# A change to a kernel

A Trainium2 kernel in Tile. Each change is traced through the code before it is run; then its result is given, and at the end why.

## The inputs

From the reference program:

~~~python
kernel_name = 'mk_conv_attn_hybrid_d2_conv_nchw96_e6d9df'
~~~

The reference program's inputs, by name, type and shape:

~~~text
x: float32 [8, 96, 64, 64]
L0_conv_norm_w: float32 [96]
L0_conv_norm_b: float32 [96]
L0_conv_in_proj_w: float32 [384, 96]
L0_conv_in_proj_b: float32 [384]
L0_conv_conv_w: float32 [192, 1, 3, 3]
L0_conv_conv_b: float32 [192]
L0_conv_x_proj_w: float32 [4, 38, 192]
L0_conv_dt_proj_w: float32 [4, 192, 6]
L0_conv_dt_proj_b: float32 [4, 192]
L0_conv_A_log: float32 [4, 192, 16]
L0_conv_Ds: float32 [4, 192]
L0_conv_out_norm_w: float32 [192]
L0_conv_out_norm_b: float32 [192]
L0_conv_out_proj_w: float32 [96, 192]
L0_conv_out_proj_b: float32 [96]
L1_attn_Wqkv: float32 [96, 288]
L1_attn_bqkv: float32 [288]
L1_attn_Wff: float32 [96, 96]
L1_attn_bff: float32 [96]
L1_ffn_W1: float32 [384, 96]
L1_ffn_b1: float32 [384]
L1_ffn_W2: float32 [96, 384]
L1_ffn_b2: float32 [96]
~~~

## The kernel

This version passes the check below. Parts that the changes do not touch are left out, as marked.

~~~python
from contextlib import ExitStack
import numpy as np
import concourse.bass as bass
import concourse.tile as tile
from concourse import mybir
from concourse._compat import with_exitstack
from concourse.masks import make_identity
F32 = mybir.dt.float32
F16 = mybir.dt.float16
BF16 = mybir.dt.bfloat16
F8 = mybir.dt.float8e5
AF = mybir.ActivationFunctionType
ALU = mybir.AluOpType
PSUM = bass.MemoryType.PSUM
DRAM = bass.MemoryType.DRAM
DIM = 96
DI = 192
NS = 16
RK = 6
KD = 4
HH = 64
L = HH * HH
F = 512
# ... lines 24 to 30 stand in the diff
    nc = tc.nc
    x, out = a["x"], a["out"]
    npair = x.shape[0] // 2
    const = ctx.enter_context(tc.tile_pool(name="const", bufs=1))
    dram = ctx.enter_context(tc.tile_pool(name="scratch", bufs=2, space=DRAM))
    def load(name, shape, dtype=F32, part=None):
        t = const.tile(shape, dtype, name=f"c_{name}")
        nc.sync.dma_start(t if part is None else t[part], a[name])
        return t
    nc.scalar.preload_act_table_set(LOGEXP)
    ident = const.tile([128, 128], F32, name="ident")
    make_identity(nc, ident)
    eps5 = const.tile([128, 1], F32, name="eps5")
    nc.vector.memset(eps5, 1e-5)
    gmat = load("gmat", [DIM, DIM])
# ... lines 46 to 75 stand in the diff
    b2q = const.tile([DIM, 1], F32, name="b2q")
    with tc.tile_pool(name="wprep", bufs=1) as wp:
        w1 = wp.tile([DIM, HID], F32, name="w1")
        nc.sync.dma_start(w1, a["w1T"])
        nc.vector.tensor_copy(w1q, w1, saturate=False)
        w2 = wp.tile([128, 3, DIM], F32, name="w2")
        nc.sync.dma_start(w2, a["w2T"])
        nc.vector.tensor_copy(w2q, w2, saturate=False)
        b1 = wp.tile([128, 3], F32, name="b1")
        nc.sync.dma_start(b1, a["b1"])
        b18 = wp.tile([128, 3], F8, name="b18")
        nc.vector.tensor_copy(b18, b1, saturate=False)
        nc.vector.tensor_copy(b1q, b18)
        b2 = wp.tile([DIM, 1], F32, name="b2")
        nc.sync.dma_start(b2, a["b2"])
        b28 = wp.tile([DIM, 1], F8, name="b28")
        nc.vector.tensor_copy(b28, b2, saturate=False)
        nc.vector.tensor_copy(b2q, b28)
    def half(T):
        return 1 if T == 2 else 0
    def front(pair, xi, zs, ybuf):
        with ExitStack() as st:
            p1 = st.enter_context(tc.tile_pool(name="p1", bufs=1))
            tmp = st.enter_context(tc.tile_pool(name="p1t", bufs=2))
            ps = st.enter_context(tc.tile_pool(name="p1ps", bufs=4, space=PSUM))
            diag = p1.tile([128, 2, 9, 128], F32, name="diag")
            for j in range(2):
                for t in range(9):
                    nc.vector.tensor_scalar(
                        diag[:, j, t, :], ident, convw[:, j, t : t + 1], None, ALU.mult
                    )
            pad = [t.rearrange("p (h w) -> p h w", w=HH + 2) for t in ybuf]
            for t in ybuf:
                nc.gpsimd.memset(t, 0.0)
            xts = []
            for b in range(2):
                xt = p1.tile([DIM, L], F32, name="xt", bufs=2)
# ... lines 113 to 115 left out
                for c in range(NCH):
                    nc.vector.bn_stats(bst[:, c, :], xt[:, bass.ts(c, F)])
                mv = tmp.tile([DIM, 2], F32, name="mv")
                nc.vector.bn_aggr(mv, bst.rearrange("p c s -> p (c s)"))
                gps = ps.tile([128, F], F32, name="gps", tag="ps")
                nc.tensor.matmul(gps[:DIM, 0:1], gmat, mv[:, 0:1], start=True, stop=True)
                gm = tmp.tile([DIM, 1], F32, name="gm")
                nc.vector.tensor_copy(gm, gps[:DIM, 0:1])
                gd = tmp.tile([DIM, 1], F32, name="gd")
                nc.vector.tensor_tensor(gd, mv[:, 0:1], gm, ALU.subtract)
                gv = tmp.tile([DIM, 1], F32, name="gv")
                nc.vector.scalar_tensor_tensor(gv, gd, gd, mv[:, 1:2], ALU.mult, ALU.add)
                vps = ps.tile([128, F], F32, name="vps", tag="ps")
                nc.tensor.matmul(vps[:DIM, 0:1], gmat, gv, start=True, stop=True)
                gr = tmp.tile([DIM, 1], F32, name="gr")
                nc.scalar.activation(gr, vps[:DIM, 0:1], AF.Ln, bias=eps5[:DIM])
                nc.scalar.activation(gr, gr, AF.Exp, scale=-0.5)
                nc.vector.tensor_scalar(xt, xt, gm, gr, ALU.subtract, ALU.mult)
                for c in range(NCH):
                    cs = bass.ts(c, F)
                    cps = ps.tile([128, F], F32, name="cps", tag="ps")
                    nc.tensor.matmul(cps[:DIM], c96, xt[:, cs], start=True, stop=True)
                    sq = tmp.tile([DIM, F], F32, name="sq")
                    nc.scalar.activation(sq, cps[:DIM], AF.Square)
                    vp = ps.tile([128, F], F32, name="vp", tag="ps")
                    nc.tensor.matmul(vp[:DIM], j96, sq, start=True, stop=True)
                    rs = tmp.tile([DIM, F], F32, name="rs")
                    nc.scalar.activation(rs, vp[:DIM], AF.Ln, bias=eps5[:DIM])
                    nc.scalar.activation(rs, rs, AF.Exp, scale=-0.5)
                    nc.vector.tensor_tensor(xt[:, cs], cps[:DIM], rs, ALU.mult)
                    nc.vector.tensor_scalar(xt[:, cs], xt[:, cs], nw, nb, ALU.mult, ALU.add)
            for b in range(2):
                xt = xts[b]
                lo = slice(64 * b, 64 * b + 64)
# ... lines 150 to 184 stand in the diff
                    pc = ps.tile([128, F], F32, name="pc", tag="ps")
                    for t in range(9):
                        dy, dx = divmod(t, 3)
                        nc.tensor.matmul(
                            pc, diag[:, half(T), t, :],
# ... lines 190 to 393 stand in the diff
            big = st.enter_context(tc.tile_pool(name="tb", bufs=1))
            tmp = st.enter_context(tc.tile_pool(name="tt", bufs=3))
            ps = st.enter_context(tc.tile_pool(name="tps", bufs=6, space=PSUM))
            psm = st.enter_context(tc.tile_pool(name="tpm", bufs=1, space=PSUM))
            def bank(name):
                return ps.tile([128, F], F32, name=name, tag="ps")
            def norm(src, dst, **kw):
                cp = bank("ncp")
                nc.tensor.matmul(cp[:DIM], c96, src, start=True, stop=True)
                sq = tmp.tile([DIM, F], F32, name="nsq")
                nc.scalar.activation(sq, cp[:DIM], AF.Square)
                vp = bank("nvp")
                nc.tensor.matmul(vp[:DIM], j96, sq, start=True, stop=True)
                rs = tmp.tile([DIM, F], F32, name="nrs")
                nc.scalar.activation(rs, vp[:DIM], AF.Ln, bias=eps5[:DIM])
                nc.scalar.activation(rs, rs, AF.Exp, scale=-0.5)
                nc.vector.tensor_tensor(dst, cp[:DIM], rs, ALU.mult, **kw)
            tn = [big.tile([DIM + 1, L], F32, name=f"tn{b}") for b in range(2)]
            for b in range(2):
                nc.gpsimd.memset(tn[b][DIM : DIM + 1], 1.0)
            pm = [psm.tile([128, F], F32, name=f"pm{b}", tag=f"pm{b}") for b in range(2)]
            nblk = L // 128
            for c in range(NCH):
                for b in range(2):
                    norm(t1[b][:, bass.ts(c, F)], tn[b][0:DIM, bass.ts(c, F)])
                for b in range(2):
                    for i in range(2 * c, 2 * c + 2):
                        pk = bank("pk")
                        for j in range(2):
                            nc.tensor.matmul(
                                pk[:, j * 2 * DIM : (j + 1) * 2 * DIM],
                                tn[b][:, bass.ts(2 * i + j, 128)], wkv, start=True, stop=True,
# ... lines 426 to 451 left out
            def ffn(b, c):
                cs = bass.ts(c, F)
                pa = bank("pa")
                nc.tensor.matmul(pa[:DIM], hm[b], tn[b][:, cs], start=True, stop=True)
                t2 = tmp.tile([DIM, F], F32, name="t2")
                nc.vector.tensor_tensor(t2, t1[b][:, cs], pa[:DIM], ALU.add)
                tq = tmp.tile([DIM, F], F8, name="tq")
                norm(t2, tq, saturate=False)
                yield
                hq = tmp.tile([128, 3, F], F8, name="hq")
                for m in range(3):
                    p1 = bank("pf1")
                    nc.tensor.matmul(p1, w1q[:, bass.ts(m, 128)], tq, start=True, stop=True)
                    h16 = tmp.tile([128, F], F16, name="h16")
                    nc.scalar.activation(h16, p1, AF.Copy)
                    nc.vector.tensor_scalar(h16, h16, b1q[:, m : m + 1], 0.0, ALU.add, ALU.max)
                    nc.vector.tensor_copy(hq[:, m], h16, saturate=False)
                yield
                p2 = bank("pf2")
                for m in range(3):
                    nc.tensor.matmul(
                        p2[:DIM], w2q[:, m], hq[:, m], start=(m == 0), stop=(m == 2)
                    )
                y16 = tmp.tile([DIM, F], F16, name="y16")
                nc.scalar.activation(y16, p2[:DIM], AF.Copy)
                nc.vector.tensor_scalar(y16, y16, b2q, None, ALU.add)
                ot = tmp.tile([DIM, F], F32, name="ot")
                nc.gpsimd.tensor_tensor(ot, t2, y16, ALU.add)
                nc.sync.dma_start(out[2 * pair + b, :, cs], ot)
            going = []
            work = [(b, c) for c in range(NCH) for b in range(2)]
            for i in range(len(work) + 2):
                if i < len(work):
# ... lines 485 to 504 stand in the diff
        return np.ascontiguousarray(
            np.stack([v[:128], np.concatenate([v[128:], v[128:]])], axis=1)
        )
    d = {}
    x = np.asarray(i["x"], f)
    d["x"] = np.ascontiguousarray(x.reshape(x.shape[0], DIM, L))
    d["nw"] = np.asarray(i["L0_conv_norm_w"], f).reshape(DIM, 1)
# ... lines 512 to 548 stand in the diff
    waug = np.concatenate([wqkv, bqkv[None]], axis=0)
    d["wkv"] = np.ascontiguousarray(waug[:, DIM:])
    d["wqT"] = np.ascontiguousarray(waug[:, :DIM].T)
    d["wff"] = np.asarray(i["L1_attn_Wff"], f)
    d["bff"] = np.asarray(i["L1_attn_bff"], f).reshape(1, DIM)
    d["w1T"] = np.ascontiguousarray(np.asarray(i["L1_ffn_W1"], f).T)
    d["b1"] = np.ascontiguousarray(np.asarray(i["L1_ffn_b1"], f).reshape(3, 128).T)
    d["w2T"] = np.ascontiguousarray(
        np.asarray(i["L1_ffn_W2"], f).T.reshape(3, 128, DIM).transpose(1, 0, 2)
    )
    d["b2"] = np.asarray(i["L1_ffn_b2"], f).reshape(DIM, 1)
    e = np.arange(DIM)
    d["gmat"] = ((e[:, None] // 3 == e[None] // 3) / 3.0).astype(f)
# ... lines 562 to 585 stand in the diff
    import concourse.tile as _tile
    from concourse import mybir as _mybir
    from concourse.bass_utils import run_bass_kernel_spmd as _run
    arrays = {f"in_{n}_dram": v for n, v in _lay_out(inputs).items()}
    shape = tuple(inputs["x"].shape)
    nc = _bacc.Bacc("TRN2", target_bir_lowering=False, num_devices=1)
    aps = {}
    for n, v in arrays.items():
        t = nc.dram_tensor(n, v.shape, _mybir.dt.from_np(v.dtype), kind="ExternalInput")
        aps[n[3:-5]] = t.ap()
    o = nc.dram_tensor("out_0_dram", (shape[0], DIM, L), F32, kind="ExternalOutput")
    aps["out"] = o.ap()
    with _tile.TileContext(nc) as tc:
        vss_attn_ffn(tc, aps)
    r = _run(nc, [arrays], core_ids=[0])
    return r.results[0]["out_0_dram"].reshape(shape)
~~~

## The check

Each version is built for the chip and then run in the instruction-level simulator with its race detector on. The run must end, and the outputs must be finite and agree with the reference within bounds. A version can fail by a data race, a semaphore race, a deadlock, NaN or inf, wrong values, a read of memory that it has not written, or a refusal by the build. The simulator fills memory that was never written with NaN and refuses most reads of bytes that still belong to an earlier tile. Tile gives a tile its slot at its first write; tiles of one tag take their slots in the order in which the code first writes them, while other ready work may be reordered; a deadlock over slots is found when the kernel is built. The race detector takes semaphore waits and drains, with what follows from them, as order. Queue order serves between TensorE's matmuls and transposes, except in the row-tile case below; on another engine it does not order a compute instruction's write after an earlier compute instruction's read, whatever the distance. It also counts as data races, when nothing orders them, two engines on one PSUM bank and 32-partition quadrant, reads included; two matmuls from different row tiles of one tiling mode into one bank and quadrant; and two Pool instructions in which different Q7 cores both read or both write the same 16 partitions, the cores being counted from each operand's start partition. A wait on an engine's compute instruction covers its earlier compute instructions. Most reads of SBUF or PSUM bytes last written under another tensor's name are refused, padding included.

## Change 1, to the kernel above

~~~diff
--- before.py
+++ after.py
@@ -24,7 +24,13 @@
 NCH = L // F
 ROWS = F // HH
 HID = 384
-HG = 4
+TC = 128
+NT = L // TC
+NR = 4
+NI = 12
+SEG = TC + 1
+W6 = 6 * SEG
+HQ = TC // 4
 LOGEXP = "natural_log_exp_and_others"
 @with_exitstack
 def vss_attn_ffn(ctx: ExitStack, tc: tile.TileContext, a: dict):
@@ -46,30 +52,40 @@
     c96 = load("c96", [DIM, DIM])
     j96 = load("j96", [DIM, DIM])
     hmask = load("hmask", [DIM, DIM])
-    c192 = load("c192", [128, 6, 128])
-    j192 = load("j192", [128, 6, 128])
-    sel = load("sel", [128, 3, NS, 128], BF16)
+    c192 = load("c192", [DIM, 2, DIM])
+    j192 = load("j192", [DIM, DIM])
     nw = load("nw", [DIM, 1])
     nb = load("nb", [DIM, 1])
     winT = load("winT", [DIM, 2 * DI])
-    inb = load("inb", [128, 2, 2])
+    inb = load("inb", [128, 2])
+    inz = load("inz", [DIM, 2])
     convw = load("convw", [128, 2, 9])
     convb = load("convb", [128, 2])
     dtb = load("dtb", [128, KD, 2])
-    ds = load("ds", [128, 2, KD])
-    onw = load("onw", [128, 2])
-    onb = load("onb", [128, 2])
-    woT = load("woT", [128, 2, DIM])
+    xw = load("xw", [128, KD, 3, 76])
+    dtw = const.tile([128, KD, 3, 128], F32, name="dtw")
+    nc.sync.dma_start(dtw[64:76], a["dtw"])
+    ds = load("ds", [DIM, 2, KD])
+    onw = load("onw", [DIM, 2])
+    onb = load("onb", [DIM, 2])
+    woT = load("woT", [DIM, 2, DIM])
     outb = load("outb", [DIM, 1])
     wkv = load("wkv", [DIM + 1, 2 * DIM])
     wqT = load("wqT", [DIM, DIM + 1])
     wff = load("wff", [DIM, DIM])
     bff = load("bff", [DIM + 1, DIM], part=slice(DIM, DIM + 1))
-    amat = load("alog", [128, KD, 2, NS])
-    nc.scalar.activation(amat, amat, AF.Exp)
-    nc.vector.tensor_scalar(amat, amat, -1.0, None, ALU.mult)
-    dsum = const.tile([128, 2], F32, name="dsum")
+    dsum = const.tile([DIM, 2], F32, name="dsum")
     nc.vector.tensor_reduce(dsum, ds, mybir.AxisListType.X, ALU.add)
+    awd = dram.tile([KD, 128, 16 * 128], F32, name="awd", bufs=1)
+    with tc.tile_pool(name="aprep", bufs=2) as wp:
+        amask = wp.tile([128, 16 * 128], F32, name="amask", bufs=1)
+        nc.sync.dma_start(amask, a["amask"])
+        for k in range(KD):
+            aw = wp.tile([128, 16 * 128], F32, name="awp")
+            nc.sync.dma_start(aw, a["alog"][k])
+            nc.scalar.activation(aw, aw, AF.Exp)
+            nc.vector.tensor_tensor(aw, aw, amask, ALU.mult)
+            nc.sync.dma_start(awd[k], aw)
     w1q = const.tile([DIM, HID], F8, name="w1q")
     w2q = const.tile([128, 3, DIM], F8, name="w2q")
     b1q = const.tile([128, 3], F32, name="b1q")
@@ -150,35 +166,31 @@
                 for c in range(NCH):
                     cs = bass.ts(c, F)
                     r0 = c * ROWS
-                    for j in range(2):
-                        pm = ps.tile([128, F], F32, name="pm", tag="ps")
+                    pm = ps.tile([128, F], F32, name="pm", tag="ps")
+                    nc.tensor.matmul(pm, winT[:, 0:128], xt[:, cs], start=True, stop=True)
+                    pl = ps.tile([128, F], F32, name="pl", tag="ps")
+                    nc.tensor.matmul(pl[lo], winT[:, 128:DI], xt[:, cs], start=True, stop=True)
+                    nc.scalar.activation(
+                        pad[b][:, r0 + 1 : r0 + 1 + ROWS, 1 : HH + 1],
+                        pm.rearrange("p (h w) -> p h w", w=HH),
+                        AF.Identity, bias=inb[:, 0:1],
+                    )
+                    nc.scalar.activation(
+                        pad[2][lo, r0 + 1 : r0 + 1 + ROWS, 1 : HH + 1],
+                        pl[lo].rearrange("p (h w) -> p h w", w=HH),
+                        AF.Identity, bias=inb[lo, 1:2],
+                    )
+                    zt = tmp.tile([DIM, 2, F], F32, name="zt")
+                    for g in range(2):
+                        pz = ps.tile([128, F], F32, name="pz", tag="ps")
                         nc.tensor.matmul(
-                            pm, winT[:, j * DI : j * DI + 128], xt[:, cs], start=True, stop=True
-                        )
-                        pl = ps.tile([128, F], F32, name="pl", tag="ps")
-                        nc.tensor.matmul(
-                            pl[lo], winT[:, j * DI + 128 : (j + 1) * DI], xt[:, cs],
+                            pz[:DIM], winT[:, DI + g * DIM : DI + (g + 1) * DIM], xt[:, cs],
                             start=True, stop=True,
                         )
-                        if j == 0:
-                            nc.scalar.activation(
-                                pad[b][:, r0 + 1 : r0 + 1 + ROWS, 1 : HH + 1],
-                                pm.rearrange("p (h w) -> p h w", w=HH),
-                                AF.Identity, bias=inb[:, 0, 0:1],
-                            )
-                            nc.scalar.activation(
-                                pad[2][lo, r0 + 1 : r0 + 1 + ROWS, 1 : HH + 1],
-                                pl[lo].rearrange("p (h w) -> p h w", w=HH),
-                                AF.Identity, bias=inb[lo, 0, 1:2],
-                            )
-                        else:
-                            zt = tmp.tile([128, 2, F], F32, name="zt")
-                            nc.scalar.activation(zt[:, 0], pm, AF.Silu, bias=inb[:, 1, 0:1])
-                            nc.scalar.activation(
-                                zt[lo, 1], pl[lo], AF.Silu, bias=inb[lo, 1, 1:2]
-                            )
-                            nc.sync.dma_start(zs[b, :, cs], zt[:, 0])
-                            nc.sync.dma_start(zs[2, lo, cs], zt[lo, 1])
+                        nc.scalar.activation(
+                            zt[:, g], pz[:DIM], AF.Silu, bias=inz[:, g : g + 1]
+                        )
+                    nc.sync.dma_start(zs[b, :, :, cs].rearrange("g p l -> p g l"), zt)
             for T in range(3):
                 for c in range(NCH):
                     r0 = c * ROWS
@@ -190,204 +202,308 @@
                             pad[T][:, r0 + dy : r0 + dy + ROWS, dx : dx + HH],
                             start=(t == 0), stop=(t == 8),
                         )
-                    silu = nc.scalar.activation(
+                    nc.scalar.activation(
                         xi[T][:, bass.ts(c, F)], pc, AF.Silu, bias=convb[:, half(T) : half(T) + 1]
                     )
-            with tc.issue_after(silu.ins):
-                nc.scalar.preload_act_table_set(LOGEXP)
-    def scan(xi, y):
+    def spread(dst, T, src):
+        if T < 2:
+            nc.sync.dma_start(dst(DI * T, 128), src)
+        else:
+            for b in range(2):
+                nc.sync.dma_start(dst(DI * b + 128, 64), src[64 * b : 64 * b + 64])
+    def prepare(xi, us, dl, du, bs, cs_):
         with ExitStack() as st:
-            wk = st.enter_context(tc.tile_pool(name="wk", bufs=2))
-            pr = st.enter_context(tc.tile_pool(name="pr", bufs=1))
-            wt = st.enter_context(tc.tile_pool(name="wt", bufs=3))
-            psb = st.enter_context(tc.tile_pool(name="psb", bufs=3, space=PSUM))
-            psc = st.enter_context(tc.tile_pool(name="psc", bufs=2, space=PSUM))
-            psy = st.enter_context(tc.tile_pool(name="psy", bufs=2, space=PSUM))
-            psm = st.enter_context(tc.tile_pool(name="psm", bufs=1, space=PSUM))
-            def view(t, k, c):
-                if k % 2 == 0:
-                    return t[:, bass.ts(c, F)].rearrange("p (h w) -> p h w", w=HH)
-                return t.rearrange("p (h w) -> p w h", w=HH)[:, bass.ts(c, ROWS), :]
-            def rows(t):
-                return t.rearrange("p (h w) -> p h w", w=HH)
+            tmp = st.enter_context(tc.tile_pool(name="p2", bufs=3))
+            ps = st.enter_context(tc.tile_pool(name="p2ps", bufs=3, space=PSUM))
+            pd = st.enter_context(tc.tile_pool(name="p2pd", bufs=4, space=PSUM))
+            for T in range(3):
+                spread(lambda o, n: us[o : o + n], T, xi[T])
+            dlv = dl.rearrange("k c s r i t -> k c (s r i) t")
+            duv = du.rearrange("k c s r i t -> k c (s r i) t")
+            for o in range(2):
+                for c in range(NCH):
+                    cs = bass.ts(c, F)
+                    if o == 0:
+                        u = [t[:, cs] for t in xi]
+                    else:
+                        u = []
+                        for T in range(3):
+                            ut = tmp.tile([128, F], F32, name=f"u{T}", bufs=2)
+                            nc.gpsimd.tensor_copy(
+                                ut.rearrange("p (w h) -> p w h", h=HH),
+                                xi[T].rearrange("p (h w) -> p w h", w=HH)[:, bass.ts(c, ROWS), :],
+                            )
+                            u.append(ut)
+                    for k in (o, o + 2):
+                        pt = ps.tile([128, F], F32, name="pt")
+                        for T in range(3):
+                            nc.tensor.matmul(
+                                pt[:76], xw[:, k, T], u[T], start=(T == 0), stop=(T == 2)
+                            )
+                        S = tmp.tile([128, F], F32, name="S")
+                        nc.scalar.activation(S[:76], pt[:76], AF.Copy)
+                        nc.sync.dma_start(bs[k, :, cs], S[0:32])
+                        nc.sync.dma_start(cs_[k, :, cs], S[32:64])
+                        for T in range(3):
+                            pq = pd.tile([128, F], F32, name="pq")
+                            nc.tensor.matmul(
+                                pq, dtw[64:76, k, T], S[64:76], start=True, stop=True
+                            )
+                            d = tmp.tile([128, F], F32, name="delta")
+                            nc.scalar.activation(
+                                d, pq, AF.Softplus, bias=dtb[:, k, half(T) : half(T) + 1]
+                            )
+                            q = tmp.tile([128, F], F32, name="du")
+                            nc.vector.tensor_tensor(q, d, u[T], ALU.mult)
+                            j = slice(c * F // TC, (c + 1) * F // TC)
+                            for v, t in ((dlv, d), (duv, q)):
+                                spread(
+                                    lambda o, n: v[k, j, o : o + n].rearrange("j p t -> p j t"),
+                                    T, t.rearrange("p (j t) -> p j t", t=TC),
+                                )
+            nc.scalar.preload_act_table_set(LOGEXP)
+    def scan(dl, du, bs, cs_, ys):
+        with ExitStack() as st:
+            st.enter_context(tc.manual_schedule())
+            one = st.enter_context(tc.tile_pool(name="s1", bufs=1))
+            wk = st.enter_context(tc.tile_pool(name="s2", bufs=2))
+            ring = st.enter_context(tc.tile_pool(name="s4", bufs=4))
+            pp = st.enter_context(tc.tile_pool(name="sps", bufs=1, space=PSUM))
+            da = [pp.tile([128, 2 * F], F32, name=f"da{i}") for i in range(3)]
+            yp = [pp.tile([128, F], F32, name=f"yp{i}") for i in range(2)]
+            cw = [one.tile([128, 8, TC], F32, name=f"cw{i}") for i in range(3)]
+            for t in da + yp:
+                nc.vector.memset(t, 0.0)
+            for t in cw:
+                nc.vector.memset(t, 0.0)
             steps = []
             for k in range(KD):
-                order = range(NCH) if k < 2 else range(NCH - 1, -1, -1)
+                order = range(NT) if k < 2 else range(NT - 1, -1, -1)
                 steps += [(k, c, i == 0) for i, c in enumerate(order)]
-            xw, dtw, S, dts, delta, du = {}, {}, {}, {}, {}, {}
-            def weights(k):
-                xw[k] = wk.tile([128, 2, 3, 128], F32, name="xw")
-                nc.sync.dma_start(xw[k], a["xw"][k])
-                dtw[k] = wk.tile([128, 3, 128], F32, name="dtw")
-                nc.sync.dma_start(dtw[k][32:44], a["dtw"][k])
-            def project(s, g):
+            N = len(steps)
+            aw, dm, bt, dut, dbu, hs, yev = {}, {}, {}, {}, {}, {}, {}
+            def load(s):
+                if s >= N:
+                    return
+                k, c, first = steps[s]
+                ts = bass.ts(c, TC)
+                if first:
+                    aw[k] = wk.tile([128, 16, 128], F32, name="aw")
+                    nc.sync.dma_start(aw[k], awd[k].rearrange("p (i m) -> p i m", m=128))
+                dm[s] = wk.tile([128, 4, TC], F32, name="dm")
+                v = dl[k, c].rearrange("s r (q e) t -> q (s r) e t", q=4)
+                nc.sync.dma_start(
+                    dm[s][:, 0:3].rearrange("p e t -> p (e t)"),
+                    v.rearrange("q p e t -> q p (e t)"),
+                )
+                for q in (0, 2):
+                    nc.sync.dma_start(dm[s][32 * q : 32 * q + 32, 3], v[q + 1, :, 0])
+                bt[s] = wk.tile([128, TC], F32, name="bt")
+                for b in range(2):
+                    nc.sync.dma_start(
+                        bt[s][64 * b : 64 * b + 64],
+                        bs[k, NS * b : NS * b + NS, ts].unsqueeze(0).to_broadcast([4, NS, TC]),
+                    )
+                for m in range(8):
+                    b = m // 4
+                    nc.sync.dma_start(
+                        cw[s % 3][NS * m : NS * m + NS, m, :], cs_[k, NS * b : NS * b + NS, ts]
+                    )
+            def fetch(g):
+                if g >= 4 * N:
+                    return
+                k, c, _ = steps[g // 4]
+                dut[g] = ring.tile([128, NI, TC], F32, name="dut")
+                nc.sync.dma_start(
+                    dut[g],
+                    du[k, c, :, g % 4].rearrange("s i t -> s (i t)").unsqueeze(1)
+                    .to_broadcast([8, NS, NI * TC]),
+                )
+            def segs(t, back):
+                o = 1 if back else 0
+                return t[:, o : o + NI * SEG].rearrange("p (i u) -> p i u", u=SEG)
+            def times(t):
+                return t[:, 0 : NI * SEG].rearrange("p (i u) -> p i u", u=SEG)[:, :, 1:]
+            def drive(g):
+                if g >= 4 * N:
+                    return
+                s, r = divmod(g, 4)
+                k, c, first = steps[s]
+                back = k >= 2
+                t = wk.tile([128, NI * SEG + 1], F32, name="dbu")
+                start = segs(t, back)[:, :, TC if back else 0]
+                if first:
+                    nc.gpsimd.memset(start, 0.0)
+                else:
+                    nc.gpsimd.tensor_copy(
+                        start, times(hs[s - 1][:, :, r])[:, :, 0 if back else TC - 1]
+                    )
+                nc.gpsimd.tensor_tensor(
+                    times(t), dut.pop(g),
+                    bt[s].unsqueeze(1).to_broadcast([128, NI, TC]), ALU.mult,
+                )
+                dbu[g] = t
+            def decay(p):
+                if p >= 8 * N:
+                    return
+                s, v = divmod(p, 8)
+                r, hf = divmod(v, 2)
+                k = steps[s][0]
+                t = da[p % 3]
+                cut = F - 3 * SEG - 1
+                for e, u, x0, x1 in (
+                    (0, 0, 0, TC), (4, 1, 0, TC), (1, 0, 0, TC), (5, 1, 0, TC), (2, 0, 0, TC),
+                    (3, 1, cut, TC), (3, 0, 0, cut),
+                ):
+                    q, ii = 2 * hf + u, e - 3 * u
+                    lo = e * SEG + 1
+                    nc.tensor.matmul(
+                        t[:, lo + x0 : lo + x1], aw[k][32 * q : 32 * q + 32, 4 * ii + r, :],
+                        dm[s][32 * q : 32 * q + 32, ii, x0:x1], start=True, stop=True,
+                    )
+                e = t[:, 0:W6].rearrange("p (i u) -> p i u", u=SEG)[:, :, 1:]
+                nc.scalar.activation(e, e, AF.Exp)
+            def run(p):
+                s, v = divmod(p, 8)
+                r, hf = divmod(v, 2)
+                if v == 0:
+                    hs[s] = wk.tile([128, NI * SEG + 1, NR], F32, name="h")
+                o = 1 if steps[s][0] >= 2 else 0
+                d = slice(None, None, -1) if o else slice(None)
+                w = slice(W6 * hf + o, W6 * hf + o + W6)
+                nc.vector.tensor_tensor_scan(
+                    hs[s][:, w, r][:, d], da[p % 3][:, o : o + W6][:, d],
+                    dbu[4 * s + r][:, w][:, d], 0.0, ALU.mult, ALU.add,
+                )
+            def sums(s, f):
+                if f == 0:
+                    yev[s] = wk.tile([128, HQ, 48], F32, name="yev")
+                h = hs[s][:, 1:, :].rearrange("p (i u) r -> p i u r", u=SEG)
+                y = yp[f % 2]
+                for j in range(8):
+                    for q in range(4):
+                        t = HQ * q + 8 * f + j
+                        nc.tensor.matmul(
+                            y[32 * q : 32 * q + 8, 48 * j : 48 * j + 48]
+                            .rearrange("p (r i) -> p i r", r=NR),
+                            cw[s % 3][:, :, t], h[:, :, t, :], start=True, stop=True,
+                        )
+                nc.scalar.activation(
+                    yev[s][:, 8 * f : 8 * f + 8, :].rearrange("p j e -> p (j e)"),
+                    y[:, 0 : 8 * 48], AF.Copy,
+                )
+            def store(s):
                 k, c, _ = steps[s]
-                if g == 0:
-                    S[s] = pr.tile([128, 2, F], BF16, name="S", bufs=2)
-                pt = psm.tile([128, F], F32, name="pt", tag="m")
-                for T in range(3):
-                    nc.tensor.matmul(
-                        pt, xw[k][:, g, T, :], view(xi[T], k, c), start=(T == 0), stop=(T == 2)
-                    )
-                Sg = S[s][:, g]
-                nc.scalar.activation(Sg, pt, AF.Copy)
-                R = pr.tile([128, F], F32, name="R")
-                nc.vector.tensor_tensor(R[64:128], pt[64:128], Sg[64:128], ALU.subtract)
-                if g == 0:
-                    dts[s] = pr.tile([128, F], F32, name="dts")
-                    nc.scalar.activation(dts[s][32:44], pt[32:44], AF.Copy)
-                nc.vector.tensor_copy(Sg[64:128], R[64:128])
-                nc.gpsimd.tensor_tensor(Sg[96:128], R[96:128], Sg[96:128], ALU.subtract)
-            def step_size(s, T):
-                k, c, _ = steps[s]
-                pt = psm.tile([128, F], F32, name="ptd", tag="m")
-                nc.tensor.matmul(
-                    pt, dtw[k][32:44, T, :], dts[s][32:44], start=True, stop=True
-                )
-                bias = dtb[:, k, half(T) : half(T) + 1]
-                r = pr.tile([128, F], F32, name="r")
-                nc.scalar.activation(r, pt, AF.Relu, bias=bias)
-                e = pr.tile([128, F], F32, name="e")
-                nc.scalar.activation(e, pt, AF.Abs, bias=bias)
-                nc.scalar.activation(e, e, AF.Exp, scale=-1.0)
-                u = pr.tile([128, F], F32, name="u")
-                nc.scalar.activation(u, e, AF.Identity, bias=1.0)
-                d = pr.tile([128, F], F32, name="delta", bufs=2)
-                nc.scalar.activation(d, u, AF.Ln)
-                nc.vector.scalar_tensor_tensor(u, u, -1.0, e, ALU.add, ALU.subtract)
-                nc.gpsimd.tensor_tensor(d, d, u, ALU.subtract)
-                nc.gpsimd.tensor_tensor(d, d, r, ALU.add)
-                q = pr.tile([128, F], F32, name="du", bufs=2)
-                nc.gpsimd.tensor_tensor(rows(q), rows(d), view(xi[T], k, c), ALU.mult)
-                delta[s, T], du[s, T] = d, q
-            def feed(s, T):
-                if s >= len(steps):
-                    return []
-                k, _, first = steps[s]
-                parts = []
-                if T == 0:
-                    if first:
-                        weights(k)
-                    parts += [lambda: project(s, 0), lambda: project(s, 1)]
-                return parts + [lambda: step_size(s, T)]
-            def unit_a(s, T, n):
-                k = steps[s][0]
-                pb = psb.tile([128, F], F32, name="pb")
-                nc.tensor.matmul(pb, sel[:, T, n, :], S[s][:, 0], start=True, stop=True)
-                pc = psc.tile([128, F], F32, name="pcc")
-                nc.tensor.matmul(pc, sel[:, T, n, :], S[s][:, 1], start=True, stop=True)
-                da = wt.tile([128, F], F32, name="da")
-                nc.scalar.activation(
-                    da, delta[s, T], AF.Exp, scale=amat[:, k, half(T), n : n + 1]
-                )
-                nc.vector.tensor_tensor(pb, pb, du[s, T], ALU.mult)
-                cc = wt.tile([128, F], F32, name="cc")
-                nc.scalar.activation(cc, pc, AF.Copy)
-                return pb, da, cc
-            state = {}
-            def unit_b(s, T, n, h, ab):
-                k, c, first = steps[s]
-                pb, da, cc = ab
-                d = slice(None) if k < 2 else slice(None, None, -1)
-                init = 0.0 if first else state[T][0][:, n : n + 1]
-                hs = h[:, n % HG]
-                nc.vector.tensor_tensor_scan(hs[:, d], da[:, d], pb[:, d], init, ALU.mult, ALU.add)
-                hc = wt.tile([128, F], F32, name="hc")
-                nc.gpsimd.tensor_tensor(hc, hs, cc, ALU.mult)
-                if n % HG == HG - 1:
-                    last = F - 1 if k < 2 else 0
-                    nc.scalar.copy(state[T][1][:, n - HG + 1 : n + 1], h[:, :, last])
-                return hc
-            def unit_c(s, T, n, py, hc):
-                k, c, _ = steps[s]
-                nc.tensor.matmul(py, ident, hc, start=(n == 0), stop=(n == NS - 1))
-                if n < NS - 1:
-                    return
-                yv = view(y[T], k, c)
-                if k == 0:
-                    nc.vector.scalar_tensor_tensor(
-                        yv, view(xi[T], k, c), dsum[:, half(T) : half(T) + 1], rows(py),
-                        ALU.mult, ALU.add,
-                    )
-                else:
-                    nc.vector.tensor_tensor(yv, yv, rows(py), ALU.add)
-            units = [(s, T, n) for s in range(len(steps)) for T in range(3) for n in range(NS)]
-            hold_a, hold_b, hold_h, hold_y = {}, {}, {}, {}
-            for part in feed(0, 0):
-                part()
-            todo = []
-            for i in range(len(units) + 3):
-                if i < len(units):
-                    s, T, n = units[i]
-                    if n == 0:
-                        assert not todo
-                        todo = feed(s, T + 1) if T < 2 else feed(s + 1, 0)
-                    if todo and n % 4 == 1:
-                        todo.pop(0)()
-                    hold_a[i] = unit_a(s, T, n)
-                if 0 <= i - 1 < len(units):
-                    s, T, n = units[i - 1]
-                    if n == 0:
-                        old = state[T][1] if not steps[s][2] else None
-                        state[T] = (old, pr.tile([128, NS], F32, name=f"st{T}", bufs=2))
-                    if n % HG == 0:
-                        hold_h = wt.tile([128, HG, F], F32, name="h", bufs=2)
-                    hold_b[i - 1] = unit_b(s, T, n, hold_h, hold_a.pop(i - 1))
-                if 0 <= i - 3 < len(units):
-                    s, T, n = units[i - 3]
-                    if n == 0:
-                        hold_y = psy.tile([128, F], F32, name="py")
-                    unit_c(s, T, n, hold_y, hold_b.pop(i - 3))
-    def back(pair, y, zs, t1):
+                for q in range(4):
+                    t0 = c * TC + q * HQ
+                    nc.sync.dma_start(ys[k, :, t0 : t0 + HQ, :], yev[s][32 * q : 32 * q + 8])
+            load(0)
+            load(1)
+            for g in range(3):
+                fetch(g)
+            drive(0)
+            decay(0)
+            decay(1)
+            for s in range(N + 1):
+                for v in range(8):
+                    p = 8 * s + v
+                    if s < N:
+                        if v % 2 == 0:
+                            fetch(p // 2 + 3)
+                            drive(p // 2 + 1)
+                        decay(p + 2)
+                        run(p)
+                    if s > 0:
+                        if v in (1, 2, 4, 5):
+                            sums(s - 1, (1, 2, 4, 5).index(v))
+                        if v == 6:
+                            store(s - 1)
+                    if v == 1 and 0 < s < N:
+                        load(s + 1)
+    def back(pair, ys, us, zs, t1):
         with ExitStack() as st:
             tmp = st.enter_context(tc.tile_pool(name="bk", bufs=2))
-            psy = st.enter_context(tc.tile_pool(name="bky", bufs=4, space=PSUM))
+            psy = st.enter_context(tc.tile_pool(name="bky", bufs=2, space=PSUM))
+            psc = st.enter_context(tc.tile_pool(name="bkc", bufs=2, space=PSUM))
             psv = st.enter_context(tc.tile_pool(name="bkv", bufs=2, space=PSUM))
             pso = st.enter_context(tc.tile_pool(name="bko", bufs=2, space=PSUM))
-            def mix(m, srcs, T, ps):
-                use = {0: ((0, 0), (1, 2)), 1: ((0, 1), (2, 2)), 2: ((3, 0), (4, 1), (5, 2))}[T]
-                for i, (w, t) in enumerate(use):
-                    nc.tensor.matmul(
-                        ps, m[:, w, :], srcs[t], start=(i == 0), stop=(i == len(use) - 1)
-                    )
             for c in range(NCH):
                 cs = bass.ts(c, F)
-                zt = tmp.tile([128, 3, F], F32, name="z3")
-                nc.sync.dma_start(zt, zs[:, :, cs].rearrange("t p l -> p t l"))
-                xr = tmp.tile([DIM, 2, F], F32, name="xr")
-                nc.sync.dma_start(
-                    xr, x[2 * pair : 2 * pair + 2, :, cs].rearrange("b p l -> p b l")
-                )
-                yc, sq = [], []
-                for T in range(3):
-                    p = psy.tile([128, F], F32, name="yc")
-                    mix(c192, [y[t][:, cs] for t in range(3)], T, p)
-                    q = tmp.tile([128, F], F32, name=f"sq{T}")
-                    nc.scalar.activation(q, p, AF.Square)
-                    yc.append(p)
-                    sq.append(q)
-                g = []
-                for T in range(3):
+                for b in range(2):
+                    zt = tmp.tile([DIM, 2, F], F32, name="z3")
+                    nc.sync.dma_start(zt, zs[b, :, :, cs].rearrange("g p l -> p g l"))
+                    ut = tmp.tile([DIM, 2, F], F32, name="ut")
+                    nc.sync.dma_start(
+                        ut,
+                        us[DI * b : DI * b + DI, cs].rearrange("(g p) l -> p g l", p=DIM),
+                    )
+                    xr = tmp.tile([DIM, F], F32, name="xr")
+                    nc.sync.dma_start(xr, x[2 * pair + b, :, cs])
+                    yk = tmp.tile([128, KD, 4, DI], F32, name="yk")
+                    for k in range(KD):
+                        for e in range(4):
+                            v = ys[k, 4 * b + e]
+                            yd = yk[:, k, :, 48 * e : 48 * e + 48]
+                            if k % 2 == 0:
+                                nc.sync.dma_start(
+                                    yd, v[cs].rearrange("(p j) e -> p j e", j=4)
+                                )
+                            else:
+                                v = v.rearrange("(w g j) e -> w g j e", w=HH, j=4)
+                                for g in range(2):
+                                    nc.sync.dma_start(
+                                        yd[64 * g : 64 * g + 64], v[:, 2 * c + g]
+                                    )
+                    yt = tmp.tile([DIM, 2, F], F32, name="yt")
+                    for g in range(2):
+                        py = psy.tile([128, F], F32, name="py")
+                        for k in range(KD):
+                            for j in range(4):
+                                if k % 2 == 0:
+                                    o = py[:DIM].rearrange("p (n j) -> p n j", j=4)[:, :, j]
+                                else:
+                                    o = py[:DIM].rearrange("p (g j w) -> p g j w", g=2, j=4)[
+                                        :, :, j
+                                    ]
+                                nc.tensor.matmul(
+                                    o, yk[:, k, j, g * DIM : (g + 1) * DIM], ident,
+                                    start=(k + j == 0), stop=(k + j == KD + 2),
+                                )
+                        nc.vector.scalar_tensor_tensor(
+                            yt[:, g], ut[:, g], dsum[:, g : g + 1], py[:DIM], ALU.mult, ALU.add
+                        )
+                    yc = []
+                    sq = tmp.tile([DIM, 2, F], F32, name="sq")
+                    for g in range(2):
+                        p = psc.tile([128, F], F32, name="yc")
+                        for i in range(2):
+                            nc.tensor.matmul(
+                                p[:DIM], c192[:, i ^ g], yt[:, i], start=(i == 0), stop=(i == 1)
+                            )
+                        nc.scalar.activation(sq[:, g], p[:DIM], AF.Square)
+                        yc.append(p)
                     pv = psv.tile([128, F], F32, name="yv")
-                    mix(j192, sq, T, pv)
-                    rs = tmp.tile([128, F], F32, name="yrs")
-                    nc.scalar.activation(rs, pv, AF.Ln, bias=eps5)
+                    for g in range(2):
+                        nc.tensor.matmul(
+                            pv[:DIM], j192, sq[:, g], start=(g == 0), stop=(g == 1)
+                        )
+                    rs = tmp.tile([DIM, F], F32, name="yrs")
+                    nc.scalar.activation(rs, pv[:DIM], AF.Ln, bias=eps5[:DIM])
                     nc.scalar.activation(rs, rs, AF.Exp, scale=-0.5)
-                    gt = tmp.tile([128, F], F32, name=f"g{T}")
-                    nc.vector.tensor_tensor(gt, yc[T], rs, ALU.mult)
-                    j = half(T)
-                    nc.vector.tensor_scalar(
-                        gt, gt, onw[:, j : j + 1], onb[:, j : j + 1], ALU.mult, ALU.add
-                    )
-                    nc.gpsimd.tensor_tensor(gt, gt, zt[:, T], ALU.mult)
-                    g.append(gt)
-                for b in range(2):
-                    lo = slice(64 * b, 64 * b + 64)
                     po = pso.tile([128, F], F32, name="po")
-                    nc.tensor.matmul(po[:DIM], woT[:, 0], g[b], start=True, stop=False)
-                    nc.tensor.matmul(po[:DIM], woT[lo, 1], g[2][lo], start=False, stop=True)
+                    for g in range(2):
+                        gt = tmp.tile([DIM, F], F32, name=f"g{g}")
+                        nc.vector.scalar_tensor_tensor(
+                            gt, yc[g][:DIM], onw[:, g : g + 1], rs, ALU.mult, ALU.mult
+                        )
+                        nc.vector.scalar_tensor_tensor(
+                            gt, gt, onb[:, g : g + 1], zt[:, g], ALU.add, ALU.mult
+                        )
+                        nc.tensor.matmul(
+                            po[:DIM], woT[:, g], gt, start=(g == 0), stop=(g == 1)
+                        )
                     nc.vector.scalar_tensor_tensor(
-                        t1[b][:, cs], po[:DIM], outb, xr[:, b], ALU.add, ALU.add
+                        t1[b][:, cs], po[:DIM], outb, xr, ALU.add, ALU.add
                     )
     def tail(pair, t1):
         with ExitStack() as st:
@@ -485,20 +601,25 @@
                     going.append(ffn(*work[i]))
                 going = [g for g in going if next(g, 0) is None]
     for pair in range(npair):
-        zs = dram.tile([3, 128, L], F32, name="zs")
-        with tc.tile_pool(name="yp", bufs=1) as yp:
-            ybuf = [yp.tile([128, (HH + 2) ** 2], F32, name=f"y{T}") for T in range(3)]
-            y = [t[:, :L] for t in ybuf]
-            with tc.tile_pool(name="xip", bufs=1) as xp:
-                xi = [xp.tile([128, L], F32, name=f"xi{T}") for T in range(3)]
+        zs = dram.tile([2, 2, DIM, L], F32, name="zs")
+        us = dram.tile([2 * DI, L], F32, name="us")
+        dl = dram.tile([KD, NT, 8, NR, NI, TC], F32, name="dl")
+        du = dram.tile([KD, NT, 8, NR, NI, TC], F32, name="du")
+        bs = dram.tile([KD, 2 * NS, L], F32, name="bs")
+        cs_ = dram.tile([KD, 2 * NS, L], F32, name="cs")
+        ys = dram.tile([KD, 8, L, 48], F32, name="ys")
+        with tc.tile_pool(name="xip", bufs=1) as xp:
+            xi = [xp.tile([128, L], F32, name=f"xi{T}") for T in range(3)]
+            with tc.tile_pool(name="yp", bufs=1) as yp:
+                ybuf = [yp.tile([128, (HH + 2) ** 2], F32, name=f"y{T}") for T in range(3)]
                 front(pair, xi, zs, ybuf)
-                scan(xi, y)
-            with tc.tile_pool(name="t1p", bufs=1) as tp:
-                t1 = [tp.tile([DIM, L], F32, name=f"t1_{b}") for b in range(2)]
-                back(pair, y, zs, t1)
-                tail(pair, t1)
+            prepare(xi, us, dl, du, bs, cs_)
+        scan(dl, du, bs, cs_, ys)
+        with tc.tile_pool(name="t1p", bufs=1) as tp:
+            t1 = [tp.tile([DIM, L], F32, name=f"t1_{b}") for b in range(2)]
+            back(pair, ys, us, zs, t1)
+            tail(pair, t1)
 def _lay_out(i):
-    import ml_dtypes
     f = np.float32
     def two(v):
         v = np.asarray(v, f)
@@ -512,37 +633,45 @@
     d["nb"] = np.asarray(i["L0_conv_norm_b"], f).reshape(DIM, 1)
     d["winT"] = np.ascontiguousarray(np.asarray(i["L0_conv_in_proj_w"], f).T)
     inb = np.asarray(i["L0_conv_in_proj_b"], f)
-    d["inb"] = np.ascontiguousarray(np.stack([two(inb[:DI]), two(inb[DI:])], axis=1))
+    def cut(v):
+        v = np.asarray(v, f)
+        return np.ascontiguousarray(np.stack([v[:DIM], v[DIM:]], axis=1))
+    d["inb"], d["inz"] = two(inb[:DI]), cut(inb[DI:])
     d["convw"] = two(np.asarray(i["L0_conv_conv_w"], f).reshape(DI, 9))
     d["convb"] = two(i["L0_conv_conv_b"])
     xp = np.asarray(i["L0_conv_x_proj_w"], f)
     wd = xp[:, :RK].transpose(0, 2, 1)
     wb = xp[:, RK : RK + NS].transpose(0, 2, 1)
     wc = xp[:, RK + NS :].transpose(0, 2, 1)
-    xw = np.zeros((KD, 128, 2, 3, 128), f)
-    dtw = np.zeros((KD, 12, 3, 128), f)
+    xw = np.zeros((128, KD, 3, 76), f)
+    dtw = np.zeros((12, KD, 3, 128), f)
     dpw = np.asarray(i["L0_conv_dt_proj_w"], f).transpose(0, 2, 1)
     places = [(0, 0, slice(0, 128), slice(0, 128)), (1, 1, slice(0, 128), slice(0, 128)),
               (2, 0, slice(0, 64), slice(128, 192)), (2, 1, slice(64, 128), slice(128, 192))]
     for T, b, rows, ch in places:
-        for base in (0, 64, 96):
-            o = base + NS * b
-            xw[:, rows, 0, T, o : o + NS] = wb[:, ch]
-            xw[:, rows, 1, T, o : o + NS] = wc[:, ch]
-        o = 32 + RK * b
-        xw[:, rows, 0, T, o : o + RK] = wd[:, ch]
-        dtw[:, RK * b : RK * (b + 1), T, rows] = dpw[:, :, ch]
+        for w, o in ((wb, NS * b), (wc, 32 + NS * b), (wd, 64 + RK * b)):
+            xw[rows, :, T, o : o + w.shape[2]] = w[:, ch].transpose(1, 0, 2)
+        dtw[RK * b : RK * (b + 1), :, T, rows] = dpw[:, :, ch].transpose(1, 0, 2)
     d["xw"], d["dtw"] = xw, dtw
     d["dtb"] = np.ascontiguousarray(
         two(np.asarray(i["L0_conv_dt_proj_b"], f).T).transpose(0, 2, 1)
     )
-    d["ds"] = two(np.asarray(i["L0_conv_Ds"], f).T)
-    d["alog"] = np.ascontiguousarray(
-        two(np.asarray(i["L0_conv_A_log"], f).transpose(1, 0, 2)).transpose(0, 2, 1, 3)
-    )
-    d["onw"] = two(i["L0_conv_out_norm_w"])
-    d["onb"] = two(i["L0_conv_out_norm_b"])
-    d["woT"] = two(np.asarray(i["L0_conv_out_proj_w"], f).T)
+    d["ds"] = cut(np.asarray(i["L0_conv_Ds"], f).T)
+    al = np.asarray(i["L0_conv_A_log"], f).reshape(KD, 4, NR, NI, NS)
+    alog = np.zeros((KD, 4, 2, 4, NR, 4, NR, 2, 4, NS), f)
+    amask = np.zeros((4, 2, 4, NR, 4, NR, 2, 4, NS), f)
+    for q in range(4):
+        n = 3 if q % 2 else 4
+        for r in range(NR):
+            for b in range(2):
+                for s in range(4):
+                    alog[:, q, b, s, r, :n, r, b, s, :] = al[:, s, r, 3 * q : 3 * q + n]
+                    amask[q, b, s, r, :n, r, b, s, :] = -1.0
+    d["alog"] = alog.reshape(KD, 128, 16 * 128)
+    d["amask"] = amask.reshape(128, 16 * 128)
+    d["onw"] = cut(i["L0_conv_out_norm_w"])
+    d["onb"] = cut(i["L0_conv_out_norm_b"])
+    d["woT"] = cut(np.asarray(i["L0_conv_out_proj_w"], f).T)
     d["outb"] = np.asarray(i["L0_conv_out_proj_b"], f).reshape(DIM, 1)
     wqkv = np.asarray(i["L1_attn_Wqkv"], f)
     bqkv = np.asarray(i["L1_attn_bqkv"], f)
@@ -562,24 +691,10 @@
     d["j96"] = np.full((DIM, DIM), 1.0 / DIM, f)
     d["c96"] = (np.eye(DIM) - 1.0 / DIM).astype(f)
     d["hmask"] = ((e[:, None] // 16 == e[None] // 16) * 16.0**-0.5).astype(f)
-    p = np.arange(128)
-    one = np.ones((128, 128))
-    h0, h1 = (p < 64) * 1.0, (p >= 64) * 1.0
-    j192 = np.stack(
-        [one, h0[:, None] * one, h1[:, None] * one, one * h0[None], one * h1[None],
-         np.outer(h0, h0) + np.outer(h1, h1)], axis=1) / DI
-    eye = np.eye(128)
-    same = np.stack([eye, 0 * eye, 0 * eye, 0 * eye, 0 * eye, eye], axis=1)
-    d["j192"] = np.ascontiguousarray(j192.astype(f))
-    d["c192"] = np.ascontiguousarray((same - j192).astype(f))
-    sel = np.zeros((128, 3, NS, 128), f)
-    for n in range(NS):
-        for base in (0, 64, 96):
-            sel[base + n, 0, n, :] = 1.0
-            sel[base + NS + n, 1, n, :] = 1.0
-            sel[base + n, 2, n, :64] = 1.0
-            sel[base + NS + n, 2, n, 64:] = 1.0
-    d["sel"] = sel.astype(ml_dtypes.bfloat16)
+    d["j192"] = np.full((DIM, DIM), 1.0 / DI, f)
+    d["c192"] = np.ascontiguousarray(
+        np.stack([np.eye(DIM) - 1.0 / DI, np.full((DIM, DIM), -1.0 / DI)], axis=1).astype(f)
+    )
     return d
 def kernel(**inputs):
     import concourse.bacc as _bacc
~~~

### Trace

1. Hunks, in order.
 - Constants: HG goes; TC=128, NT=32, NR=4, NI=12, SEG=129, W6=774 and HQ=32 come.
 - Const loads: `c192`, `j192`, `xw`, `dtw[64:76]`, `ds` and others are reshaped; `awd` (DRAM) is built through `aprep`.
 - `front`: the z half becomes two 96-channel groups, written to `zs`.
 - `prepare` is new: `us`, `dl`, `du`, `bs` and `cs_` in DRAM; PSUM 3+4 banks; `AF.Softplus`.
 - `scan` is new: `da0..2` (two banks each), `yp0..1`, `cw0..2`, and rings for dm, bt, dbu, h, yev, aw and dut.
 - `back` reads `ys` and `us`, with strided PSUM accumulation in `py`.
 - Driver: new DRAM tiles and pool nesting. `_lay_out`: matching layouts.

2. Const. `dtw` is written only at partitions 64..75 and read only as `dtw[64:76, k, T]`, with `S[64:76]` as rhs. Both start at partition 64, a legal row tile, with K=12. `alog` is padded with zeros; exp gives 1 and the mask gives 0, so no stray term remains. `awd[k]` is fully written by DMA from `aw`.

3. `front`. `pz[:DIM]` takes winT columns 192..287 and 288..383. Both `zt` groups are written before the DMA. `inb[lo, 1:2]` exists for both halves because `two` duplicates the last 64 channels. This closes.

4. `prepare`. Is each channel placed right? `spread` writes 128 rows at 192*T, and for T=2 64 rows at 128 and at 320. The merged axis (s r i) is 8*4*12=384, so all rows are covered. `xw` yields rows 0..31 B, 32..63 C, 64..75 dt; `S[:76]` is copied before the three reads. For odd k, `ut` holds the column-major chunk, full 512. For c=7, j is 28..31. PSUM uses 7 banks. `AF.Softplus` replaces a hand-made form. The Trainium skill says the back end puts a table load before every activation that needs one, so the trailing LOGEXP preload does not decide values. Whether this build and simulator offer Softplus is not shown by these lines.

5. PSUM space in `scan`: `da` 3*2 plus `yp` 2 is 8 banks, exactly full. `back` has 2+2+2+2=8. SBUF in `scan`: wk is 2*(8192+2048+512+6196+24784+6144)=95752 B, ring 24576 B, cw 12288 B, about 130 KiB beside modest constants. It fits.

6. `decay`, bank crossing. Segment e starts at 129e+1; e=3 is 388..515 and crosses 512. `cut`=512-387-1=124, so (3,0,0,124) writes 388..511 and (3,1,124,128) writes 512..515. Do two row tiles meet in one bank? Bank 0 gets e=0,1,2 and the start of 3, all u=0, row tile 2hf. Bank 1 gets the end of 3 and 4,5, all u=1, row tile 2hf+1. None meet. Between p and p+3 the tile goes through Exp and the scan, whose waits order the next matmuls.

7. Data for the crossing: u=0 with e=3 reads ii=3, filled by `dm[s][32 * q : 32 * q + 32, 3]` for q=0,2 from group q+1, element 0. For odd q, ii is 0..2, so its unfilled plane 3 is not read. `alog` gives even q n=4, odd q n=3, which agrees. Partition order (b s r) matches dm's (s r).

8. Separators. Forward, o=0: the scan reads 0..773; indices 0,129,...,645 were zeroed by the memset and no matmul or Exp touches them. State becomes 0*prev + `dbu` start. Backward, o=1: 774 down to 1; the starts are 774,645,...,129. The last matmul ends at 773, so 774 stays zero. For hf=1 `w` is 774..1547 forward and 775..1548 backward, inside 1549. The `dbu` starts are 129i forward and 129(i+1) backward, all written by Pool.

9. `drive` timing. g=4s is built at v=6 of step s-1 and reads `hs[s-1]` plane r=0, scanned at v=0,1. Plane 3 is read at p=8s+4, long after. Index 129i+128 forward (129i+1 backward) is written. The Pool copy and multiply start at partition 0, so each core keeps its own partitions.

10. Rings under `manual_schedule`. `dut` has four slots; fetch(4) at p=2 reuses dut0, consumed by drive(0). `dm` and `bt`: load(s+1) at v=1 of s reuses s-1; decay(8s-1) was issued at p=8s-3 and drive(4s-1) at p=8s-4. `cw[(s+1)%3]` was last used by sums(s-2) in step s-1. `h` for s+1 reuses s-1, whose sums end at v=5 of s. `dbu[g+1]` reuses g-1, already scanned. At the end, s=128 runs only sums and store(127); the guards stop load, fetch, drive and decay. Each wait points to earlier-issued work, so no slot cycle appears.

11. `sums`. t=32q+8f+j runs 0..127 over f=0..3. Outputs of 8 partitions lie at quadrant q, columns 48j..48j+47. The four column tiles share one bank but not a quadrant, with all 128 rows used. ACT reads all 128 partitions of columns 0..383; partitions 8..31 of each quadrant hold the memset zeros. The Trainium skill on PSUM says `first_mm` clears bits, not data, so those zeros stay readable. `cw` columns are fully defined: memset once, then only diagonal blocks rewritten. The last h index read is 1+11*129+127=1547, written.

12. `back`. Does one start suffice? Only k=0,j=0 starts; it clears the bank's bits in three quadrants and writes every fourth column. j=1..3 find clear bits and overwrite; k=1 then adds everywhere. Stop falls at k=3,j=3 (6). Even k: partition p, plane j is position 4p+j, output column 4n+j. Odd k: partition 64g+w is row 4(2c+g)+j, output (4g+j)*64+w. Both agree. `yk` is fully written by four 48-column pieces; `(r i)` order equals the channel order in `ys`. Squares and gating read `yc` on ACT then DVE, one tensor, so Tile serializes the bank. Each DVE instruction has at most one PSUM tensor input.

13. DMA shapes: `dut` is [128,12,128] from [8,16,1536], `bt` [64,128] from [4,16,128]. Counts agree (196608, 8192); only sources repeat, which is allowed. The DMA builder's shape check is not printed.

14. Weighing: space, banks, row tiles, separators, rings and layouts all close. The riskiest new access is the two-bank `da` with alternate row tiles, closed by the `cut` split in `decay`. Softplus and the broadcast DMA shapes remain as build or simulator risks without a line against them. The forecast is that the version passes.

Verdict before the run: it passes the check (chance of passing: 73 in 100).

### Result

The version passed the check.

## Why change 1 passed

A near version failed with a data race:

~~~text
PsumBankConflict: PSUM bank conflict (core 0): PE WRITE(da0_2111) and the earlier PE WRITE(da0_2111) both use PSUM bank 0, partitions 0-31, and nothing orders them: the earlier instruction is PE instruction #513 and engine PE is only synchronized with PE instructions through #508. PSUM collision: two Tensor Engine matmuls from different row tiles (stationary operands at SBUF partitions 0 and 32, tiling mode 32x128) write the same PSUM bank quadrant (partitions 0-127 and 0-127) without ordering. The PE array runs different row tiles of one tiling mode concurrently; on trn2 this is NRT error 1004 (PSUM_COLLISION) at 4 or more fp32 columns per matmul and silently wrong sums at 1-2 columns.
[cut]
~~~

From that version to this one:

~~~diff
--- before.py
+++ after.py
@@ -77,10 +77,10 @@
     dsum = const.tile([DIM, 2], F32, name="dsum")
     nc.vector.tensor_reduce(dsum, ds, mybir.AxisListType.X, ALU.add)
-    awd = dram.tile([KD, 128, NI * 128], F32, name="awd", bufs=1)
+    awd = dram.tile([KD, 128, 16 * 128], F32, name="awd", bufs=1)
     with tc.tile_pool(name="aprep", bufs=2) as wp:
-        amask = wp.tile([128, NI * 128], F32, name="amask", bufs=1)
+        amask = wp.tile([128, 16 * 128], F32, name="amask", bufs=1)
         nc.sync.dma_start(amask, a["amask"])
         for k in range(KD):
-            aw = wp.tile([128, NI * 128], F32, name="awp")
+            aw = wp.tile([128, 16 * 128], F32, name="awp")
             nc.sync.dma_start(aw, a["alog"][k])
             nc.scalar.activation(aw, aw, AF.Exp)
@@ -289,8 +289,14 @@
                 ts = bass.ts(c, TC)
                 if first:
-                    aw[k] = wk.tile([128, NI, 128], F32, name="aw")
+                    aw[k] = wk.tile([128, 16, 128], F32, name="aw")
                     nc.sync.dma_start(aw[k], awd[k].rearrange("p (i m) -> p i m", m=128))
-                dm[s] = wk.tile([128, 3, TC], F32, name="dm")
-                nc.sync.dma_start(dm[s].rearrange("p e t -> p (e t)"), dl[k, c].rearrange("s r (q e) t -> q (s r) (e t)", q=4))
+                dm[s] = wk.tile([128, 4, TC], F32, name="dm")
+                v = dl[k, c].rearrange("s r (q e) t -> q (s r) e t", q=4)
+                nc.sync.dma_start(
+                    dm[s][:, 0:3].rearrange("p e t -> p (e t)"),
+                    v.rearrange("q p e t -> q p (e t)"),
+                )
+                for q in (0, 2):
+                    nc.sync.dma_start(dm[s][32 * q : 32 * q + 32, 3], v[q + 1, :, 0])
                 bt[s] = wk.tile([128, TC], F32, name="bt")
                 for b in range(2):
@@ -345,22 +351,15 @@
                 k = steps[s][0]
                 t = da[p % 3]
-                mm = {}
-                for e, x0, x1 in (
-                    (0, 0, TC), (4, 0, TC), (1, 0, TC), (5, 0, TC), (2, 0, TC),
-                    (3, F - 3 * SEG - 1, TC), (3, 0, F - 3 * SEG - 1),
+                cut = F - 3 * SEG - 1
+                for e, u, x0, x1 in (
+                    (0, 0, 0, TC), (4, 1, 0, TC), (1, 0, 0, TC), (5, 1, 0, TC), (2, 0, 0, TC),
+                    (3, 1, cut, TC), (3, 0, 0, cut),
                 ):
-                    q, ii = divmod(6 * hf + e, 3)
+                    q, ii = 2 * hf + u, e - 3 * u
                     lo = e * SEG + 1
-                    mm[e] = nc.tensor.matmul(
+                    nc.tensor.matmul(
                         t[:, lo + x0 : lo + x1], aw[k][32 * q : 32 * q + 32, 4 * ii + r, :],
                         dm[s][32 * q : 32 * q + 32, ii, x0:x1], start=True, stop=True,
                     )
-                tc.add_manual_dep(
-                    mm[3].ins, mm[2].ins.name,
-                    mybir.DependencyInfo(
-                        mybir.DependencyClass.Sync, mybir.DependencyReason.DATA
-                    ),
-                    reason="two row tiles in one bank",
-                )
                 e = t[:, 0:W6].rearrange("p (i u) -> p i u", u=SEG)[:, :, 1:]
                 nc.scalar.activation(e, e, AF.Exp)
@@ -469,5 +468,5 @@
                                 nc.tensor.matmul(
                                     o, yk[:, k, j, g * DIM : (g + 1) * DIM], ident,
-                                    start=(k == 0), stop=(k == KD - 1),
+                                    start=(k + j == 0), stop=(k + j == KD + 2),
                                 )
                         nc.vector.scalar_tensor_tensor(
@@ -659,14 +658,16 @@
     )
     d["ds"] = cut(np.asarray(i["L0_conv_Ds"], f).T)
-    al = np.asarray(i["L0_conv_A_log"], f).reshape(KD, 4, NR, 4, 3, NS)
-    alog = np.zeros((KD, 4, 2, 4, NR, 3, NR, 2, 4, NS), f)
-    amask = np.zeros((4, 2, 4, NR, 3, NR, 2, 4, NS), f)
-    for r in range(NR):
-        for b in range(2):
-            for s in range(4):
-                alog[:, :, b, s, r, :, r, b, s, :] = al[:, s, r]
-                amask[:, b, s, r, :, r, b, s, :] = -1.0
-    d["alog"] = alog.reshape(KD, 128, NI * 128)
-    d["amask"] = amask.reshape(128, NI * 128)
+    al = np.asarray(i["L0_conv_A_log"], f).reshape(KD, 4, NR, NI, NS)
+    alog = np.zeros((KD, 4, 2, 4, NR, 4, NR, 2, 4, NS), f)
+    amask = np.zeros((4, 2, 4, NR, 4, NR, 2, 4, NS), f)
+    for q in range(4):
+        n = 3 if q % 2 else 4
+        for r in range(NR):
+            for b in range(2):
+                for s in range(4):
+                    alog[:, q, b, s, r, :n, r, b, s, :] = al[:, s, r, 3 * q : 3 * q + n]
+                    amask[q, b, s, r, :n, r, b, s, :] = -1.0
+    d["alog"] = alog.reshape(KD, 128, 16 * 128)
+    d["amask"] = amask.reshape(128, 16 * 128)
     d["onw"] = cut(i["L0_conv_out_norm_w"])
     d["onb"] = cut(i["L0_conv_out_norm_b"])
~~~

The easiest place to break was segment e=3, columns 388..515 of `da`, which crosses the bank edge at 512. The near version took `q, ii = divmod(6 * hf + e, 3)`, so both pieces of e=3 used row tile 2hf+1. The piece in columns 388..511 shared bank 0 with e=0, 1, 2 from row tile 2hf. The message says this: `da0_2111`, bank 0, stationary operands at partitions 0 and 32, with PE synchronized only through #508 while the earlier write is #513. The pair is likely e=2 and the first piece of e=3; the `Sync` manual dependency evidently left it unordered.

Here `(3, 0, 0, cut)` takes row tile 2hf and `(3, 1, cut, TC)` takes 2hf+1, so within one `decay` call each bank sees one row tile. The plane ii=3 comes from `v[q + 1, :, 0]` and the `n = 3 if q % 2 else 4` weights. The rule stands in the message and in the Trainium skill on PSUM.

`start=(k + j == 0)` prevents a second fault. By the skill's `first_mm` rule, the old `start=(k == 0)` cleared the bank's bits at each j, so k=1 would overwrite the columns of j=0..2. The printed message does not show that failure.

The trace in hindsight. The forecast was right. Step 6 decided it: `cut`=124 puts 388..511 in bank 0 under u=0 and 512..515 in bank 1 under u=1. Step 7 closed the data side, and step 12 closed the bits in `py`. The recounts hold: 95752 B for wk, 1547 as the last h index, stop at 3+3=6. The result settles the doubts left in steps 4 and 13: this build and simulator accept `AF.Softplus`, and the broadcast DMA shapes are accepted. Those two steps left builder behaviour open rather than guessing it. No chip run is shown.

To carry over. When short-K matmuls from different row tiles fill one PSUM tensor wider than a bank, list for each bank the start partition of every stationary operand, splitting the segment that crosses the edge. Where accumulating outputs are interleaved in one bank, count how many matmuls carry `start=True`.
